# A change to a kernel

A Trainium2 kernel in raw Bass. Each change is traced through the code before it is run; then its result is given, and at the end why.

## The inputs

From the reference program:

~~~python
kernel_name = 'mk_gnn_ffn_d2_gnn_r16_7dde6c'
~~~

The reference program's inputs, by name, type and shape:

~~~text
x: float32 [3125, 256]
src: int32 [103125]
dst: int32 [103125]
edge_attr_8: float32 [103125, 8]
L0_gnn_W: float32 [256, 256]
L0_gnn_a_left: float32 [8, 32]
L0_gnn_a_right: float32 [8, 32]
L0_ffn_gate_w: float32 [256, 16]
L0_ffn_gate_b: float32 [16]
L0_ffn_w1: float32 [16, 256, 512]
L0_ffn_w2: float32 [16, 256, 512]
L0_ffn_w3: float32 [16, 512, 256]
L1_gnn_W1: float32 [256, 256]
L1_gnn_as1: float32 [256]
L1_gnn_ad1: float32 [256]
L1_gnn_b1: float32 [256]
L1_gnn_W2: float32 [256, 256]
L1_gnn_as2: float32 [256]
L1_gnn_ad2: float32 [256]
L1_gnn_b2: float32 [256]
L1_gnn_W3: float32 [256, 256]
L1_gnn_as3: float32 [256]
L1_gnn_ad3: float32 [256]
L1_gnn_b3: float32 [256]
L1_ffn_attention_mask: float32 [8, 1, 1, 256]
L1_ffn_wr: float32 [256, 1]
L1_ffn_br: float32 [1]
L1_ffn_w1: float32 [256, 1024]
L1_ffn_b1: float32 [1024]
L1_ffn_w2: float32 [1024, 256]
L1_ffn_b2: float32 [256]
~~~

## The kernel

This version passes the check below. Parts that the changes do not touch are left out, as marked.

~~~python
import numpy as np
import concourse.bass as bass
from concourse import mybir
from contextlib import ExitStack
F32 = mybir.dt.float32
BF16 = mybir.dt.bfloat16
I32 = mybir.dt.int32
ALU = mybir.AluOpType
ACT = mybir.ActivationFunctionType
AX = mybir.AxisListType
P = 128
N = 3125
D = 256
E = 103125
HEADS, CH = 8, 32
NB = -(-N // P)
# ... lines 17 to 19 left out
NS = SA * SC
# ... lines 21 to 30 left out
SLOPE = 0.2
PAD = 4000.0
BIG = 1024.0
NEG = -1.0e30
WQ, WPQ = 2, WIN // 2
def new_semaphore(nc, g, name):
    s = nc.alloc_semaphore(name)
    g["semaphores"][-1].append(s)
    return s
# ... lines 40 to 47 left out
    def __init__(self, eng, sem, base=0):
        self.eng, self.sem, self.base, self.n = eng, sem, base, 0
# ... lines 50 to 53 left out
    def wait(self):
        self.eng.wait_ge(self.sem, self.base + self.n)
# ... lines 56 to 58 left out
        sb = lambda n, s, d=F32: ctx.enter_context(nc.sbuf_tensor(n, s, d))
        sem = lambda n: new_semaphore(nc, g, n)
# ... lines 61 to 78 left out
        rows = sb("rows", [1, 4, WIN])
        zero = sb("zero_row", [1, WIN])
        psT = [ctx.enter_context(nc.psum_tensor(f"psT{i}", [P, 512], F32)) for i in range(2)]
        s_pad, s_in, s_ci, s_f, s_T, s_Tc, s_mm, s_mmd, s_mmb, s_v, s_w, s_wd, s_wr = (
            sem(n) for n in ("s_pad", "s_in", "s_ci", "s_f", "s_T", "s_Tc", "s_mm", "s_mmd", "s_mmb", "s_v",
                             "s_w", "s_wd", "s_wr"))
        full = (E // P) // P * P
        rest = E // P - full
        tail = E - (E // P) * P
        block = ctx.enter_context(nc.Block())
# ... lines 89 to 141 left out
                    nc.tensor.transpose(psT[n % 2][:, 0:r], ef[0:r, k, q, :], g["ident"][0:r, 0:r]).then_inc(s_T, 1)
# ... lines 143 to 215 left out
        sb = lambda n, s, d=F32: ctx.enter_context(nc.sbuf_tensor(n, s, d))
        sem = lambda n: new_semaphore(nc, g, n)
# ... lines 218 to 235 left out
        s_k, s_c, s_st, s_oh, s_used, s_xst, s_xoh, s_xused, s_log, s_mask = (
            sem(n) for n in ("s_k", "s_c", "s_stage", "s_onehots", "s_used", "s_xstage", "s_xonehots", "s_xused",
                             "s_log", "s_mask"))
        s_out = [sem(f"s_out{i}") for i in range(ROWS)]
        block = ctx.enter_context(nc.Block())
# ... lines 241 to 327 left out
        def _(pool):
            nc.gpsimd.iota(first[:, :], [[-P, WIN]], base=0, channel_multiplier=0,
                           allow_small_or_imprecise_dtypes=True).then_inc(s_c, 1)
# ... lines 331 to 369 left out
FULL = N // P
# ... lines 371 to 387 left out
PART = 5
NPART = NB // PART
EXTRA = N - FULL * P
assert NPART * PART == NB and EXTRA > 0
@phase
def node_phase(nc, g, name, xt, x_in=None, y=None, y_in=None, x_out=None, unit=False, xn_out=None, xn_store=None,
               gelu=False, layernorm=True, add_loops=False):
    with ExitStack() as ctx:
        sb = lambda n, s, d=F32: ctx.enter_context(nc.sbuf_tensor(f"{name}_{n}", s, d))
        sem = lambda n: new_semaphore(nc, g, f"{name}_{n}")
        ps = [ctx.enter_context(nc.psum_tensor(f"{name}_ps{i}", [P, 512], F32)) for i in range(4)]
        s_gelu, s_pad, s_sum, s_c, s_mv, s_sq, s_n, s_T, s_xt, s_out = (
            sem(n) for n in ("s_gelu", "s_pad", "s_sum", "s_c", "s_mv", "s_sq", "s_n", "s_T", "s_xt", "s_out"))
        s_in = [sem(f"s_in{i}") for i in range(NPART)]
# ... lines 402 to 404 left out
            xn = xn_out if xn_out is not None else sb("xn", [P, NB, D])
            st = sb("st", [P, NB, 6])
            mv = sb("mv", [P, NB, 2])
            rs = sb("rs", [P, 4, NB])
# ... lines 409 to 415 left out
        block = ctx.enter_context(nc.Block())
        sums = NPART if y is not None else 0
        if add_loops:
            @block.gpsimd
            def _(pool):
                pool.wait_ge(s_lexp, 1)
                nc.gpsimd.tensor_scalar(lv[:, 2, :], lv[:, 1, :], 1.0, None, ALU.add).then_inc(s_lone, 1)
                pool.wait_ge(s_lln, 1)
                nc.gpsimd.tensor_scalar(lv[:, 3, :], lv[:, 2, :], -1.0, None, ALU.mult).then_inc(s_lneg, 1)
# ... lines 425 to 468 left out
            def step(ins):
                c(ins)
                c.wait()
# ... lines 472 to 541 left out
def project_phase(nc, g, name, xt, hx, w, a_l, a_r, heads, w_is_out_in):
    R = D + 2 * heads
    with ExitStack() as ctx:
        sb = lambda n, s, d=F32: ctx.enter_context(nc.sbuf_tensor(f"{name}_{n}", s, d))
        sem = lambda n: new_semaphore(nc, g, f"{name}_{n}")
        wn = sb("wn", [P, 2, D])
        wT = sb("wT", [P, 2, D])
        A = sb("A", [P, 2, 2 * heads])
        wx = sb("wx", [P, 2, R])
# ... lines 551 to 556 left out
        s_le, s_z, s_a, s_w, s_T, s_Tc, s_A, s_wx, s_h, s_hc, s_l, s_lc, s_st = (
            sem(n) for n in ("s_le", "s_z", "s_a", "s_w", "s_T", "s_Tc", "s_A", "s_wx", "s_h", "s_hc", "s_l", "s_lc", "s_st"))
        block = ctx.enter_context(nc.Block())
# ... lines 560 to 580 left out
        def _(pe):
# ... lines 582 to 584 left out
                    last = nc.tensor.transpose(ps[k][:, m * P:(m + 1) * P], wn[:, m, k * P:(k + 1) * P], g["ident"][:, :])
# ... lines 586 to 594 left out
            for b in range(NB):
# ... lines 596 to 600 left out
                last.then_inc(s_h, 1)
            pe.wait_ge(s_le, 1)
            for j in range(NL):
                nc.tensor.transpose(psl[j % 2][0:LR, 0:P], le[:, j * LR:(j + 1) * LR], g["ident"][:, :]).then_inc(s_l, 1)
        @block.vector
        def _(dve):
            nc.vector.memset(A[:, :, :], 0.0).then_inc(s_z, 1)
            for k in range(2):
                dve.wait_ge(s_T, k + 1)
                nc.vector.tensor_copy(wT[:, k, :], ps[k][:, 0:D]).then_inc(s_Tc, 1)
            dve.wait_ge(s_Tc, 2)
            for k in range(2):
# ... lines 613 to 615 left out
                nc.vector.tensor_copy(wx[:, k, 0:D], io[:, k, :]).then_inc(s_wx, 1)
            for b in range(NB):
                dve.wait_ge(s_h, b + 1)
                nc.vector.tensor_copy(hx[:, b, :], ps[b % 4][:, 0:R]).then_inc(s_hc, 1)
        @block.scalar
        def _(act):
            act.wait_ge(s_hc, NB)
            nc.scalar.activation(le[:, :].rearrange("p (h b) -> p h b", b=NB),
                                 hx[:, :, D + heads:R].rearrange("p b h -> p h b"), ACT.Copy).then_inc(s_le, 1)
            for j in range(NL):
                act.wait_ge(s_l, j + 1)
                nc.scalar.activation(lr[:, 0, j, :], psl[j % 2][0:LR, 0:P], ACT.Copy)
                nc.scalar.activation(lr[:, 1, j, :], psl[j % 2][0:LR, 0:P], ACT.Copy, scale=SLOPE).then_inc(s_lc, 1)
TG = [7, 6, 6, 6]
# ... lines 630 to 865 stand in the diff
def heads_phase(nc, g, hx, y_dram):
    with ExitStack() as ctx:
        sb = lambda n, s, d=F32: ctx.enter_context(nc.sbuf_tensor(f"hd_{n}", s, d))
        sem = lambda n: new_semaphore(nc, g, f"hd_{n}")
        el = sb("el", [P, HG, 2, NS])
        sc = sb("scores", [P, 3, NS])
        mask = sb("mask", [P, 2, NS])
        pT = sb("probsT", [P, 2, 7 * P])
        nm = sb("negmax", [P, 3])
        den = sb("den", [P, 3, HG, 2])
        rden = sb("rden", [P, 3, HG])
        spare = sb("spare", [1, 1])
        oT = sb("sumsT", [P, HG, P])
        fold = sb("fold", [P, CH])
        y = sb("y_stage", [P, 3, P])
        psT = [ctx.enter_context(nc.psum_tensor(f"hd_psT{i}", [P, 1024], F32)) for i in range(2)]
        psO = [ctx.enter_context(nc.psum_tensor(f"hd_psO{i}", [P, 512], F32)) for i in range(3)]
        psY = ctx.enter_context(nc.psum_tensor("hd_psY", [P, 512], F32))
        names = ("s_leaky", "s_nm", "s_exp", "s_turned", "s_copied", "s_products", "s_sum", "s_rden", "s_y", "s_oT", "s_yT",
                 "s_slope", "s_fold")
        s_lk, s_nm, s_ex, s_T, s_ev, s_mm, s_sum, s_rd, s_y, s_oT, s_yT, s_sl, s_fold = (sem(n) for n in names)
        s_mask = [sem(f"s_mask{i}") for i in range(2)]
        s_store = [sem(f"s_store{i}") for i in range(3)]
        s_el = [sem(f"s_el{h}") for h in range(HG)]
        block = ctx.enter_context(nc.Block())
        BLOCKS = PASSES * NB
        UNITS = BLOCKS * HG
        CG = P // CH
        halves = (slice(0, CUT), slice(CUT, NS))
        def load_el(eng, q, h, i):
            rows = (g["el_dram"], g["el_slope_dram"])[i]
            eng.dma_start(el[:, h, i, :], rows[q * HG + h:q * HG + h + 1, 0:NS].broadcast_to([P, NS])).then_inc(s_el[h], 16)
# ... lines 898 to 911 left out
        def _(pool):
            for B in range(BLOCKS):
                q, b = B // NB, B % NB
                pool.wait_ge(s_y, B + 1)
                nc.gpsimd.dma_start(y_dram[b * P:(b + 1) * P, q * P:(q + 1) * P], y[:, B % 3, :]).then_inc(s_store[B % 3], 16)
            for i in range(3):
                pool.wait_ge(s_store[i], 16 * len(range(i, BLOCKS, 3)))
        @block.scalar
        def _(act):
            def exps(u, j):
                B, k = u // HG, u % HG
                if j == 0:
                    act.wait_ge(s_nm, u + 1)
                    if k == 0 and B >= 3:
                        act.wait_ge(s_y, B - 2)
                nc.scalar.activation(sc[:, u % 3, halves[j]], sc[:, u % 3, halves[j]], ACT.Exp, scale=-1.0,
                                     bias=nm[:, u % 3:u % 3 + 1], accum_out=den[:, B % 3, k, j:j + 1]).then_inc(s_ex, 1)
            def copy_out(u, gi):
                n = u * 4 + gi
                act.wait_ge(s_T, n + 1)
                if n >= 2:
                    act.wait_ge(s_mm, n - 1)
                w = TG[gi] * P
                nc.scalar.activation(pT[:, gi % 2, 0:w], psT[gi % 2][:, 0:w], ACT.Copy).then_inc(s_ev, 1)
            def slope_el(h):
                act.wait_ge(s_el[h], 16)
                nc.scalar.activation(el[:, h, 1, :], el[:, h, 0, :], ACT.Copy, scale=SLOPE).then_inc(s_sl, 1)
# ... lines 939 to 952 left out
            nc.vector.tensor_reduce(fold[:, :], g["ident"][:, :].rearrange("p (j c) -> p c j", c=CH), AX.X,
                                    ALU.add).then_inc(s_fold, 1)
# ... lines 955 to 974 left out
            def sums(B):
                i = B % 3
                dve.wait_ge(s_ex, (B + 1) * HG * 2)
                nc.vector.tensor_tensor(rden[:, i, :], den[:, i, :, 0], den[:, i, :, 1], ALU.add).then_inc(s_sum, 1)
                dve.wait_ge(s_sum, B + 1)
                nc.vector.reciprocal(rden[:, i, :], rden[:, i, :]).then_inc(s_rd, 1)
                dve.wait_ge(s_mm, (B + 1) * HG * 4)
                nc.vector.tensor_copy(oT[:, :, :].rearrange("p h n -> p (h n)"), psO[i][:, 0:HG * P]).then_inc(s_oT, 1)
# ... lines 983 to 1004 left out
        def _(pe):
            pe.wait_ge(s_fold, 1)
            def transposes(n):
# ... lines 1008 to 1012 left out
                for t in range(TG[gi]):
                    c0 = (T0[gi] + t) * P
                    r = min(P, NS - c0)
                    last = nc.tensor.transpose(psT[gi % 2][0:r, t * P:(t + 1) * P], sc[:, u % 3, c0:c0 + r], g["ident"][:, :])
                last.then_inc(s_T, 1)
            def products(n):
                u, gi = n // 4, n % 4
                B, h = u // HG, u % HG
                pe.wait_ge(s_ev, n + 1)
                if gi == 0 and h == 0 and B >= 3:
                    pe.wait_ge(s_y, B - 2)
                c0 = (B // NB * HG + h) * CH
                for t in range(TG[gi]):
                    tt = T0[gi] + t
                    r = min(P, NS - tt * P)
                    cg = tt % CG
                    last = nc.tensor.matmul(psO[B % 3][cg * CH:(cg + 1) * CH, h * P:(h + 1) * P], hx[0:r, tt, c0:c0 + CH],
                                            pT[0:r, gi % 2, t * P:(t + 1) * P], start=tt < CG, stop=tt >= sum(TG) - CG)
                last.then_inc(s_mm, 1)
            def transpose_sums(B):
                pe.wait_ge(s_oT, B + 1)
                for h in range(HG):
                    last = nc.tensor.matmul(psY[:, h * CH:(h + 1) * CH], oT[:, h, :], fold[:, :], start=True, stop=True)
                last.then_inc(s_yT, 1)
            transposes(0)
            for n in range(UNITS * 4):
                if n + 1 < UNITS * 4:
                    transposes(n + 1)
                products(n)
# ... lines 1042 to 1047 stand in the diff
HALF = CT * P // 2
assert NCH * CT == NB and HALF <= 512
HB = HID // P
NT = (2 * N + XE * (P - 1)) // P
assert NT % 2 == 0
NPAIR = NT // 2
@phase
def router_phase(nc, g, xt, tok, wgt, tile_e, spare, a):
    with ExitStack() as ctx:
        sb = lambda n, s, d=F32: ctx.enter_context(nc.sbuf_tensor(f"rt_{n}", s, d))
        sem = lambda n: new_semaphore(nc, g, f"rt_{n}")
# ... lines 1059 to 1061 left out
        pr = sb("probs", [P, NB, XE])
# ... lines 1063 to 1072 left out
        before = sb("before", [P, P])
        floor = sb("tile_floor", [P, XE, NB])
        full = sb("tile_used", [P, XE, NB])
# ... lines 1076 to 1099 left out
        s_in, s_io, s_l, s_c, s_z, s_e, s_one, s_hot, s_rank, s_zero, s_clear, s_sel, s_inv = (
            sem(n) for n in ("s_in", "s_io", "s_l", "s_c", "s_z", "s_e", "s_one", "s_hot", "s_rank", "s_zero", "s_clear",
                             "s_selectors", "s_inverse"))
        block = ctx.enter_context(nc.Block())
        rows = lambda b: P if b < FULL else EXTRA
# ... lines 1105 to 1159 left out
        def _(act):
            act.wait_ge(s_z, 1)
            nc.scalar.activation(lg[:, :, :], lg[:, :, :], ACT.Exp).then_inc(s_e, 1)
# ... lines 1163 to 1167 left out
            def step(ins):
                c(ins)
                c.wait()
# ... lines 1171 to 1242 left out
def moe_phase(nc, g, tile_e, tok, wgt, xn_rows, x_rows, a):
    with ExitStack() as ctx:
        sb = lambda n, s, d=F32: ctx.enter_context(nc.sbuf_tensor(f"moe_{n}", s, d))
        sem = lambda n: new_semaphore(nc, g, f"moe_{n}")
# ... lines 1247 to 1249 left out
        xT = sb("xT", [P, 2, 2, P])
# ... lines 1251 to 1255 left out
        psT = ctx.enter_context(nc.psum_tensor("moe_ps_hT", [P, 512], F32))
        psx = ctx.enter_context(nc.psum_tensor("moe_ps_xT", [P, 512], F32))
        pso = [ctx.enter_context(nc.psum_tensor(f"moe_o{i}", [P, 512], F32)) for i in range(2)]
        s_w = [sem(f"s_w{i}") for i in range(4)]
        s_x = [sem(f"s_x{i}") for i in range(2)]
        s_st = sem("s_added")
        s_ready, s_xt, s_xc, s_h1, s_h2, s_sil, s_hid, s_ht, s_hc, s_o, s_y = (
            sem(n) for n in ("s_weights", "s_x_transposed", "s_x_copied", "s_h1", "s_h2", "s_silu", "s_hidden",
                             "s_h_transposed", "s_h_copied", "s_out", "s_y"))
        block = ctx.enter_context(nc.Block())
        ident = g["ident"]
# ... lines 1267 to 1317 left out
            def transpose_x(t, s):
                pe.wait_ge(s_x[s], t * 8 + (16 - 8 * s))
                for k in range(2):
                    last = nc.tensor.transpose(psx[:, k * P:(k + 1) * P], x[:, s, k * P:(k + 1) * P], ident[:, :])
                last.then_inc(s_xt, 1)
            def products(out, s, e, i, done):
                for k in range(2):
                    last = nc.tensor.matmul(out[:, :], xT[:, s, k, :], line(w12[:, bass.ds(e, 1), i, k, :]),
                                            start=k == 0, stop=k == 1)
                last.then_inc(done, 1)
# ... lines 1328 to 1368 left out
            def copy_h(t):
                act.wait_ge(s_ht, t + 1)
                if not first(t, 1):
                    act.wait_ge(s_o, t)
                nc.scalar.activation(hT[:, :, :].rearrange("p m n -> p (m n)"), psT[:, :], ACT.Copy).then_inc(s_hc, 1)
            def step(t, s):
                act.wait_ge(s_h1, t + 1)
                if not first(t, 2):
                    act.wait_ge(s_ht, t - 1)
                nc.scalar.activation(hid[:, s, :], ps1[:, :], ACT.Silu).then_inc(s_sil, 1)
                if not first(t, 1):
                    copy_h(t - 1)
# ... lines 1381 to 1384 left out
            def copy_x(t, s):
                dve.wait_ge(s_xt, t + 1)
                nc.vector.tensor_copy(xT[:, s, :, :].rearrange("p k n -> p (k n)"), psx[:, 0:2 * P]).then_inc(s_xc, 1)
# ... lines 1388 to 1392 left out
            def step(t, s):
                dve.wait_ge(s_sil, t + 1)
                dve.wait_ge(s_h2, t + 1)
                nc.vector.tensor_tensor(hid[:, s, :], hid[:, s, :], ps2[:, :], ALU.mult).then_inc(s_hid, 1)
                if not final(t, 1):
                    copy_x(t + 1, 1 - s)
                if not first(t, 1):
                    copy_y(t - 1, 1 - s)
# ... lines 1401 to 1408 left out
def mod_phase(nc, g, xt, xn, ff, a, x3, out):
    with ExitStack() as ctx:
        sb = lambda n, s, d=F32: ctx.enter_context(nc.sbuf_tensor(f"mod_{n}", s, d))
        sem = lambda n: new_semaphore(nc, g, f"mod_{n}")
# ... lines 1413 to 1433 left out
        (s_wr, s_in, s_k, s_w, s_wt, s_wd, s_row, s_res, s_sum, s_h, s_hid, s_o, s_ff, s_c, s_y1, s_y2, s_st) = (
            sem(n) for n in names)
        block = ctx.enter_context(nc.Block())
# ... lines 1437 to 1565 left out
def program(nc, a, out):
    g = {"semaphores": []}
    with ExitStack() as ctx:
        sb = lambda n, s, d=F32: ctx.enter_context(nc.sbuf_tensor(n, s, d))
        dram = lambda n, s: nc.dram_tensor(n, s, F32).ap()
# ... lines 1571 to 1577 left out
        x1 = dram("x1", [NP + P, D])
        xn1 = dram("xn1_dram", [NP + P, D])
        x3 = dram("x3", [N, D])
        g["ident"] = sb("ident", [P, P])
# ... lines 1582 to 1589 left out
        y_dram = dram("y_dram", [NP, D])
        with ExitStack() as s:
            hx = s.enter_context(nc.sbuf_tensor("hx0", [P, NB, D + 2 * HEADS], F32))
            with ExitStack() as s2:
                xt = s2.enter_context(nc.sbuf_tensor("xt0", [P, 2, NP], F32))
                node_phase(nc, g, "n0", xt, x_in=a["x"], add_loops=True)
                project_phase(nc, g, "p0", xt, hx, a["L0_gnn_W"], a["L0_gnn_a_left"], a["L0_gnn_a_right"], HEADS, True)
            heads_phase(nc, g, hx, y_dram)
        tok = sb("slot_token", [P, NT], I32)
        wgt = sb("slot_gate", [P, NT])
        tile_e = sb("tile_expert", [1, NT], I32)
        with ExitStack() as s:
            xt = s.enter_context(nc.sbuf_tensor("xt1", [P, 2, NP], F32))
            with nc.sbuf_tensor("y1", [P, NB, D], F32) as y:
# ... lines 1604 to 1618 stand in the diff
_INS = ["x", "src", "dst", "L0_gnn_W", "L0_gnn_a_left", "L0_gnn_a_right", "L0_ffn_gate_w", "L0_ffn_gate_b", "L0_ffn_w1",
        "L0_ffn_w2", "L0_ffn_w3", "L1_gnn_W1", "L1_gnn_as1", "L1_gnn_ad1", "L1_gnn_b1", "L1_gnn_W2", "L1_gnn_as2",
        "L1_gnn_ad2", "L1_gnn_b2", "L1_gnn_W3", "L1_gnn_as3", "L1_gnn_ad3", "L1_gnn_b3", "L1_ffn_wr", "L1_ffn_br",
        "L1_ffn_w1", "L1_ffn_b1", "L1_ffn_w2", "L1_ffn_b2"]
def kernel(**inputs):
# ... lines 1624 to 1635 left out
~~~

## The check

Each version is built for the chip and then run in the instruction-level simulator with its race detector on. The run must end, and the outputs must be finite and agree with the reference within bounds. A version can fail by a data race, a semaphore race, a deadlock, NaN or inf, wrong values, a read of memory that it has not written, or a refusal by the build. The simulator fills memory that was never written with NaN and refuses most reads of bytes that still belong to an earlier tile. The race detector takes semaphore waits and drains, with what follows from them, as order. Queue order serves between TensorE's matmuls and transposes, except in the row-tile case below; on another engine it does not order a compute instruction's write after an earlier compute instruction's read, whatever the distance. It also counts as data races, when nothing orders them, two engines on one PSUM bank and 32-partition quadrant, reads included; two matmuls from different row tiles of one tiling mode into one bank and quadrant; and two Pool instructions in which different Q7 cores both read or both write the same 16 partitions, the cores being counted from each operand's start partition. A wait on an engine's compute instruction covers its earlier compute instructions. Most reads of SBUF or PSUM bytes last written under another tensor's name are refused, padding included.

## Change 1, to the kernel above

~~~diff
--- before.py
+++ after.py
@@ -630,236 +630,6 @@
 T0 = [sum(TG[:i]) for i in range(4)]
 CUT = T0[2] * P
 assert sum(TG) * P >= NS > (sum(TG) - 1) * P
-@phase
-def attention_phase(nc, g, name, hx, y, heads, h0, H, body, bias=None, y_dram=None):
-    HC = D // heads
-    W = H * HC
-    CG = P // HC if H > 1 else 1
-    assert H == 1 or W == P
-    MS = 2 if H > 1 else 3
-    assert body % 3 == 0 and body % MS == 0
-    with ExitStack() as ctx:
-        sb = lambda n, s, d=F32: ctx.enter_context(nc.sbuf_tensor(f"{name}_{n}", s, d))
-        sem = lambda n: new_semaphore(nc, g, f"{name}_{n}")
-        el = sb("el", [P, H, 2, NS])
-        sc = sb("scores", [P, 3, NS])
-        mask = sb("mask", [P, MS, NS])
-        pT = sb("probsT", [P, 2, 7 * P])
-        nm = sb("negmax", [P, 3])
-        den = sb("den", [P, 3, H, 2])
-        rden = sb("rden", [P, 3, H])
-        spare = sb("spare", [1, 1])
-        bb = sb("bias", [P, D]) if bias is not None else None
-        has = sb("has_edge", [P, NB]) if bias is not None else None
-        psT = [ctx.enter_context(nc.psum_tensor(f"{name}_psT{i}", [P, 1024], F32)) for i in range(2)]
-        psO = [ctx.enter_context(nc.psum_tensor(f"{name}_psO{i}", [P, 512], F32)) for i in range(3)]
-        if H > 1:
-            oT = sb("sumsT", [P, H, P])
-            fold = sb("fold", [P, HC])
-            psY = ctx.enter_context(nc.psum_tensor(f"{name}_psY", [P, 512], F32))
-        s_oT, s_yT, s_sl, s_fold = sem("s_oT"), sem("s_yT"), sem("s_slope_el"), sem("s_fold")
-        names = ("s_leaky", "s_nm", "s_ex", "s_T", "s_ev", "s_mm", "s_sum", "s_rd", "s_has",
-                 "s_y", "s_bias")
-        s_lk, s_nm, s_ex, s_T, s_ev, s_mm, s_sum, s_rd, s_has, s_y, s_bias = (
-            sem(n) for n in names)
-        s_mask = [sem(f"s_mask{i}") for i in range(body)]
-        s_store, s_free = sem("s_store"), sem("s_free")
-        s_el = [sem(f"s_el{h}") for h in range(H)]
-        block = ctx.enter_context(nc.Block())
-        LOOP = (NB - (1 if H > 1 else 2)) // body
-        T_CREDIT, EV_CREDIT, MM_CREDIT, Y_CREDIT, NM_CREDIT = 12, 2, 2, 3, MS * H
-        halves = (slice(0, CUT), slice(CUT, NS))
-        def bodies(eng, emit):
-            with eng.Fori(0, LOOP) as i:
-                emit(i * body, body, False)
-            emit(LOOP * body, NB - LOOP * body, True)
-        def col(t, b, c):
-            return t[:, bass.ds(b, 1), c:c + 1].rearrange("p o c -> p (o c)")
-        def load_el(eng, h):
-            eng.dma_start(el[:, h, 0, :], g["el_dram"][h0 + h:h0 + h + 1, 0:NS].broadcast_to([P, NS])).then_inc(s_el[h], 16)
-        @block.sync
-        def _(sp):
-            load_el(sp, 0)
-            if bias is not None:
-                sp.dma_start(bb[:, :], bias.rearrange("(o n) -> o n", o=1).broadcast_to([P, D])).then_inc(s_bias, 16)
-            def emit(b, n, last):
-                for i in range(n):
-                    sp.wait_ge(s_nm, (b + i) * H + H)
-                    sp.dma_start(mask[:, i % MS, :],
-                                 g["mask_dram"][bass.ds((b + i) * P, P), :]).then_inc(s_mask[i % body], 16)
-            bodies(sp, emit)
-        if y_dram is not None:
-            @block.gpsimd
-            def _(pool):
-                pool.sem_inc(s_free, 3)
-                def emit(b, n, last):
-                    for i in range(n):
-                        pool.wait_ge(s_y, b + (i + 1 + Y_CREDIT))
-                        nc.gpsimd.dma_start(y_dram[bass.ds((b + i) * P, P), h0 * HC:h0 * HC + W], y[:, i % 3, :]).then_inc(s_store, 16)
-                        pool.wait_ge(s_store, (b + i) * 16 + 16)
-                        pool.sem_inc(s_free, 1)
-                bodies(pool, emit)
-        @block.scalar
-        def _(act):
-            def exps(b, k, j):
-                if j == 0:
-                    act.wait_ge(s_nm, b * H + (k + 1 + NM_CREDIT))
-                    if k % H == 0:
-                        act.wait_ge(s_y, b + (k // H + 1))
-                nc.scalar.activation(sc[:, k % 3, halves[j]], sc[:, k % 3, halves[j]], ACT.Exp, scale=-1.0,
-                                     bias=nm[:, k % 3:k % 3 + 1], accum_out=den[:, k // H % 3, k % H, j:j + 1]).then_inc(s_ex, 1)
-            def copy_out(b, k, gi):
-                n = (b * H + k) * 4 + gi
-                act.wait_ge(s_T, n + (T_CREDIT + 1))
-                act.wait_ge(s_mm, n + (MM_CREDIT - 1))
-                w = TG[gi] * P
-                nc.scalar.activation(pT[:, gi % 2, 0:w], psT[gi % 2][:, 0:w], ACT.Copy).then_inc(s_ev, 1)
-            def emit(b, n, last):
-                U = n * H
-                for k in range(U):
-                    for gi in range(4):
-                        copy_out(b, k, gi)
-                        if gi % 2 == 1 and (not last or k + 1 < U):
-                            exps(b, k + 1, gi // 2)
-            def slope_el(h):
-                act.wait_ge(s_el[h], 16)
-                nc.scalar.activation(el[:, h, 1, :], el[:, h, 0, :], ACT.Copy, scale=SLOPE).then_inc(s_sl, 1)
-            slope_el(0)
-            for h in range(1, H):
-                load_el(act, h)
-            exps(0, 0, 0)
-            exps(0, 0, 1)
-            for h in range(1, H):
-                slope_el(h)
-            bodies(act, emit)
-        @block.vector
-        def _(dve):
-            dve.sem_inc(s_y, Y_CREDIT)
-            dve.sem_inc(s_nm, NM_CREDIT)
-            if H > 1:
-                nc.vector.tensor_reduce(fold[:, :], g["ident"][:, :].rearrange("p (j c) -> p c j", c=HC), AX.X,
-                                        ALU.add).then_inc(s_fold, 1)
-            if bias is not None:
-                dve.wait_ge(s_bias, 16)
-            def maxima(b, k):
-                u = b * H + k
-                c = k % 3
-                if k % H == 0:
-                    i = k // H
-                    dve.wait_ge(s_mask[i % body], (b // body + i // body) * 16 + 16 if isinstance(b, int)
-                                else b // body * 16 + (i // body * 16 + 16))
-                if k < H:
-                    dve.wait_ge(s_sl, k + 1)
-                dve.wait_ge(s_T, u * 4 + (T_CREDIT - 8))
-                nc.vector.scalar_tensor_tensor(sc[:, c, :], el[:, k % H, 0, :], col(hx, b + k // H, D + h0 + k % H),
-                                               el[:, k % H, 1, :], ALU.subtract, ALU.min).then_inc(s_lk, 1)
-                dve.wait_ge(s_lk, u + 1)
-                nc.vector.memset(spare[:, :], 0.0)
-                nc.vector.tensor_tensor_reduce(out=sc[:, c, :], in0=sc[:, c, :], in1=mask[:, k // H % MS, :],
-                                               scale=1.0, scalar=3.0e38, op0=ALU.add, op1=ALU.min,
-                                               accum_out=nm[:, c:c + 1]).then_inc(s_nm, 1)
-                if bias is not None:
-                    dve.wait_ge(s_nm, u + (NM_CREDIT + 1))
-                    nc.vector.tensor_scalar(has[:, bass.ds(b + k, 1)], nm[:, c:c + 1], -NEG / 2, None, ALU.is_lt)
-            def sums(b, k):
-                blk = b + k // H
-                i = k // H % 3
-                dve.wait_ge(s_ex, (b * H + k) * 2 + 2)
-                nc.vector.tensor_tensor(rden[:, i, :], den[:, i, :, 0], den[:, i, :, 1], ALU.add).then_inc(s_sum, 1)
-                dve.wait_ge(s_sum, blk + 1)
-                nc.vector.reciprocal(rden[:, i, :], rden[:, i, :]).then_inc(s_rd, 1)
-                dve.wait_ge(s_rd, blk + 1)
-                if bias is not None:
-                    nc.vector.tensor_tensor(rden[:, i, :], rden[:, i, :], has[:, bass.ds(blk, 1)], ALU.mult).then_inc(s_has, 1)
-                    dve.wait_ge(s_has, blk + 1)
-                dve.wait_ge(s_mm, (b * H + k) * 4 + (4 + MM_CREDIT))
-                if y_dram is not None:
-                    dve.wait_ge(s_free, blk + 1)
-                if H > 1:
-                    nc.vector.tensor_copy(oT[:, :, :].rearrange("p h n -> p (h n)"), psO[i][:, 0:H * P]).then_inc(s_oT, 1)
-            def rows(b, k):
-                blk = b + k // H
-                i = k // H % 3
-                if H > 1:
-                    dve.wait_ge(s_yT, blk + 1)
-                o = y[:, bass.ds(blk, 1), :] if y_dram is None else y[:, i:i + 1, :]
-                if bias is None:
-                    nc.vector.tensor_tensor(o.rearrange("p o (h c) -> p (o h) c", h=H),
-                                            psY[:, 0:W].rearrange("p (h c) -> p h c", h=H),
-                                            rden[:, i, :].rearrange("p (h o) -> p h o", o=1).broadcast_to([P, H, HC]),
-                                            ALU.mult).then_inc(s_y, 1)
-                else:
-                    nc.vector.scalar_tensor_tensor(o.rearrange("p o c -> p (o c)"), psO[i][:, 0:D], rden[:, i, 0:1],
-                                                   bb[:, :], ALU.mult, ALU.add).then_inc(s_y, 1)
-            def emit(b, n, last):
-                U = n * H
-                for k in range(U):
-                    if not last or k + 2 < U:
-                        maxima(b, k + 2)
-                    if k == U - 1 or H == 1:
-                        sums(b, k)
-                        rows(b, k)
-                    elif k and k % H == 0:
-                        sums(b, k - 1)
-                    elif k > H and k % H == 1:
-                        rows(b, k - 2)
-            maxima(0, 0)
-            maxima(0, 1)
-            bodies(dve, emit)
-        @block.tensor
-        def _(pe):
-            if H > 1:
-                pe.wait_ge(s_fold, 1)
-            pe.sem_inc(s_T, T_CREDIT)
-            pe.sem_inc(s_mm, MM_CREDIT)
-            pe.sem_inc(s_ev, EV_CREDIT)
-            def transposes(b, n):
-                k, gi = n // 4, n % 4
-                if gi % 2 == 0:
-                    pe.wait_ge(s_ex, (b * H + k) * 2 + (gi // 2 + 1))
-                pe.wait_ge(s_ev, b * H * 4 + (n + EV_CREDIT - 1))
-                for t in range(TG[gi]):
-                    c0 = (T0[gi] + t) * P
-                    r = min(P, NS - c0)
-                    last = nc.tensor.transpose(psT[gi % 2][0:r, t * P:(t + 1) * P], sc[:, k % 3, c0:c0 + r], g["ident"][:, :])
-                last.then_inc(s_T, 1)
-            def products(b, n):
-                k, gi = n // 4, n % 4
-                pe.wait_ge(s_ev, b * H * 4 + (n + EV_CREDIT + 1))
-                if gi == 0 and k % H == 0:
-                    pe.wait_ge(s_y, b + (k // H + 1))
-                h = k % H
-                c0 = (h0 + h) * HC
-                for t in range(TG[gi]):
-                    tt = T0[gi] + t
-                    r = min(P, NS - tt * P)
-                    probs, feats = pT[0:r, gi % 2, t * P:(t + 1) * P], hx[0:r, tt, c0:c0 + HC]
-                    if H > 1:
-                        cg = tt % CG
-                        last = nc.tensor.matmul(psO[k // H % 3][cg * HC:(cg + 1) * HC, h * P:(h + 1) * P], feats, probs,
-                                                start=tt < CG, stop=tt >= sum(TG) - CG)
-                    else:
-                        last = nc.tensor.matmul(psO[k % 3][:, 0:D], probs, feats, start=tt == 0, stop=tt == sum(TG) - 1)
-                last.then_inc(s_mm, 1)
-            def transpose_sums(b, blk):
-                pe.wait_ge(s_oT, b + (blk + 1))
-                for h in range(H):
-                    last = nc.tensor.matmul(psY[:, h * HC:(h + 1) * HC], oT[:, h, :], fold[:, :], start=True, stop=True)
-                last.then_inc(s_yT, 1)
-            def emit(b, n, last):
-                G = n * H * 4
-                for i in range(G):
-                    if not last or i + 1 < G:
-                        transposes(b, i + 1)
-                    products(b, i)
-                    k = i // 4
-                    if H > 1 and i % 4 == 3:
-                        if k and k % H == 0:
-                            transpose_sums(b, k // H - 1)
-                        if k == n * H - 1:
-                            transpose_sums(b, n - 1)
-            transposes(0, 0)
-            bodies(pe, emit)
 HG = P // CH
 PASSES = HEADS // HG
 @phase
@@ -1042,6 +812,378 @@
                 if n % (4 * HG) == 3 and n > 4 * HG:
                     transpose_sums(n // (4 * HG) - 1)
             transpose_sums(BLOCKS - 1)
+R1 = D + 2
+LAYERS = 3
+@phase
+def node_project_phase(nc, g, x_in, wx, hx, el, a):
+    with ExitStack() as ctx:
+        sb = lambda n, s, d=F32: ctx.enter_context(nc.sbuf_tensor(f"np_{n}", s, d))
+        sem = lambda n: new_semaphore(nc, g, f"np_{n}")
+        x = sb("x", [P, NB, D])
+        xn = sb("xn", [P, NB, D])
+        st = sb("st", [P, NB, 6])
+        mv = sb("mv", [P, NB, 2])
+        rs = sb("rs", [P, 4, NB])
+        xT = sb("xT", [P, 2, 2, P])
+        av = sb("a", [P, LAYERS, 2, 2])
+        wT = sb("wT", [P, 2, D])
+        psX = [ctx.enter_context(nc.psum_tensor(f"np_x{i}", [P, 512], F32)) for i in range(2)]
+        psH = [ctx.enter_context(nc.psum_tensor(f"np_h{i}", [P, 512], F32)) for i in range(2)]
+        psW = [ctx.enter_context(nc.psum_tensor(f"np_w{i}", [P, 512], F32)) for i in range(2)]
+        psE = ctx.enter_context(nc.psum_tensor("np_e", [P, 512], F32))
+        names = ("s_pad", "s_c", "s_mv", "s_sqrt", "s_n", "s_xT", "s_xc", "s_h", "s_hc", "s_e", "s_ec",
+                 "s_wT", "s_wTc", "s_wa", "s_wx", "s_w", "s_a")
+        (s_pad, s_c, s_mv, s_sq, s_n, s_xT, s_xc, s_h, s_hc, s_e, s_ec, s_wT, s_wTc, s_wa, s_wx, s_w, s_a) = (
+            sem(n) for n in names)
+        s_in = [sem(f"s_in{i}") for i in range(NPART)]
+        block = ctx.enter_context(nc.Block())
+        @block.sync
+        def _(sp):
+            for p in range(NPART):
+                b = p * PART
+                full = min(PART, FULL - b)
+                sp.dma_start(x[:, b:b + full, :],
+                             x_in[b * P:(b + full) * P, :].rearrange("(b p) f -> p b f", p=P)).then_inc(s_in[p], 16)
+                if full < PART:
+                    sp.wait_ge(s_pad, 1)
+                    sp.dma_start(x[0:EXTRA, FULL, :], x_in[FULL * P:N, :]).then_inc(s_in[p], 16)
+            for l in range(LAYERS):
+                sp.dma_start(wx[l][:, :, 0:D], a[f"L1_gnn_W{l + 1}"].rearrange("(k p) n -> p k n", p=P)).then_inc(s_w, 16)
+                for i, n in enumerate(("as", "ad")):
+                    sp.dma_start(av[:, l, :, i:i + 1], a[f"L1_gnn_{n}{l + 1}"].rearrange("(k p o) -> p k o", p=P, o=1),
+                                 allow_slow_non_contiguous=True).then_inc(s_a, 16)
+        @block.vector
+        def _(dve):
+            c = Chain(dve, s_c)
+            def step(ins):
+                c(ins)
+                c.wait()
+            nc.vector.memset(x[:, FULL, :], 0.0).then_inc(s_pad, 1)
+            for p in range(NPART):
+                dve.wait_ge(s_in[p], 16 if p < NPART - 1 else 32)
+                for b in range(p * PART, (p + 1) * PART):
+                    c(nc.vector.bn_stats(st[:, b, :], x[:, b, :]))
+                c.wait()
+                for b in range(p * PART, (p + 1) * PART):
+                    c(nc.vector.bn_aggr(mv[:, b, :], st[:, b, :]))
+            c.wait()
+            nc.vector.tensor_scalar(rs[:, 0, :], mv[:, :, 1], 1e-5, None, ALU.add).then_inc(s_mv, 1)
+            dve.wait_ge(s_sq, 1)
+            step(nc.vector.reciprocal(rs[:, 1, :], rs[:, 1, :]))
+            step(nc.vector.tensor_tensor(rs[:, 2, :], mv[:, :, 1], rs[:, 1, :], ALU.mult))
+            step(nc.vector.tensor_tensor(rs[:, 2, :], rs[:, 2, :], rs[:, 1, :], ALU.mult))
+            nc.vector.tensor_scalar(rs[:, 0, :], rs[:, 2, :], 0.0, 1e-8, ALU.is_equal, ALU.mult).then_inc(s_mv, 1)
+            dve.wait_ge(s_sq, 2)
+            dve.wait_ge(s_mv, 2)
+            step(nc.vector.tensor_tensor(rs[:, 3, :], rs[:, 3, :], rs[:, 0, :], ALU.add))
+            step(nc.vector.reciprocal(rs[:, 3, :], rs[:, 3, :]))
+            step(nc.vector.tensor_tensor(rs[:, 1, :], rs[:, 1, :], rs[:, 3, :], ALU.mult))
+            def copy_h(b):
+                dve.wait_ge(s_h, b + 1)
+                nc.vector.tensor_copy(hx[:, b, :], psH[b % 2][:, 0:R1]).then_inc(s_hc, 1)
+            for b in range(NB):
+                nc.vector.tensor_scalar(xn[:, b, :], x[:, b, :], mv[:, b, 0:1], rs[:, 1, b:b + 1],
+                                        ALU.subtract, ALU.mult).then_inc(s_n, 1)
+                if b >= 4:
+                    copy_h(b - 4)
+            for b in range(NB - 4, NB):
+                copy_h(b)
+        @block.scalar
+        def _(act):
+            for l in range(LAYERS):
+                for k in range(2):
+                    act.wait_ge(s_wT, 2 * l + k + 1)
+                    if l:
+                        act.wait_ge(s_wa, 2 * l)
+                    nc.scalar.activation(wT[:, k, :], psW[k][:, 0:D], ACT.Copy).then_inc(s_wTc, 1)
+                for k in range(2):
+                    act.wait_ge(s_wa, 2 * l + k + 1)
+                    nc.scalar.activation(wx[l][:, k, D:D + 1], psW[k][:, D + 1:D + 2], ACT.Copy, scale=1.0 - SLOPE).then_inc(s_wx, 1)
+                    nc.scalar.activation(wx[l][:, k, D + 1:R1], psW[k][:, D:D + 1], ACT.Copy, scale=-1.0).then_inc(s_wx, 1)
+            act.wait_ge(s_mv, 1)
+            nc.scalar.activation(rs[:, 1, :], rs[:, 0, :], ACT.Sqrt).then_inc(s_sq, 1)
+            act.wait_ge(s_mv, 2)
+            nc.scalar.activation(rs[:, 3, :], rs[:, 2, :], ACT.Sqrt, scale=float(D)).then_inc(s_sq, 1)
+            def copy_x(b):
+                act.wait_ge(s_xT, b + 1)
+                if b >= 2:
+                    act.wait_ge(s_h, b - 1)
+                nc.scalar.activation(xT[:, b % 2, :, :].rearrange("p k n -> p (k n)"), psX[b % 2][:, 0:2 * P],
+                                     ACT.Copy).then_inc(s_xc, 1)
+            def copy_el(b):
+                act.wait_ge(s_e, b + 1)
+                w = min(P, NS - b * P)
+                e = psE[:, b % 2 * P:b % 2 * P + w]
+                nc.scalar.activation(el[:, 0, b * P:b * P + w], e, ACT.Copy)
+                nc.scalar.activation(el[:, 1, b * P:b * P + w], e, ACT.Copy, scale=SLOPE).then_inc(s_ec, 1)
+            for b in range(NB):
+                copy_x(b)
+                if b >= 3:
+                    copy_el(b - 3)
+            for b in range(NB - 3, NB):
+                copy_el(b)
+        @block.tensor
+        def _(pe):
+            for l in range(LAYERS):
+                pe.wait_ge(s_w, 16 * (l + 1))
+                if l:
+                    pe.wait_ge(s_wx, 4 * l)
+                for k in range(2):
+                    for m in range(2):
+                        last = nc.tensor.transpose(psW[k][:, m * P:(m + 1) * P], wx[l][:, m, k * P:(k + 1) * P], g["ident"][:, :])
+                    last.then_inc(s_wT, 1)
+                pe.wait_ge(s_wTc, 2 * l + 2)
+                pe.wait_ge(s_a, 32 * (l + 1))
+                for k in range(2):
+                    for m in range(2):
+                        last = nc.tensor.matmul(psW[k][:, D:D + 2], wT[:, m, k * P:(k + 1) * P], av[:, l, m, :],
+                                                start=m == 0, stop=m == 1)
+                    last.then_inc(s_wa, 1)
+            pe.wait_ge(s_wx, 4)
+            def transpose_x(b):
+                pe.wait_ge(s_n, b + 1)
+                if b >= 2:
+                    pe.wait_ge(s_xc, b - 1)
+                for k in range(2):
+                    last = nc.tensor.transpose(psX[b % 2][:, k * P:(k + 1) * P], xn[:, b, k * P:(k + 1) * P], g["ident"][:, :])
+                last.then_inc(s_xT, 1)
+            def project(b):
+                pe.wait_ge(s_xc, b + 1)
+                if b >= 2:
+                    pe.wait_ge(s_hc, b - 1)
+                for k in range(2):
+                    last = nc.tensor.matmul(psH[b % 2][:, 0:R1], xT[:, b % 2, k, :], wx[0][:, k, :], start=k == 0, stop=k == 1)
+                last.then_inc(s_h, 1)
+            def spread_el(b):
+                pe.wait_ge(s_hc, b + 1)
+                if b >= 2:
+                    pe.wait_ge(s_ec, b - 1)
+                nc.tensor.matmul(psE[:, b % 2 * P:(b % 2 + 1) * P], hx[:, b, D + 1:R1].broadcast_to([P, P]), g["ident"][:, :],
+                                 start=True, stop=True).then_inc(s_e, 1)
+            for b in range(NB + 2):
+                if b < NB:
+                    transpose_x(b)
+                if 1 <= b <= NB:
+                    project(b - 1)
+                if b >= 2:
+                    spread_el(b - 2)
+@phase
+def layers_phase(nc, g, wx, hx, el, y_last, a):
+    with ExitStack() as ctx:
+        sb = lambda n, s, d=F32: ctx.enter_context(nc.sbuf_tensor(f"ly_{n}", s, d))
+        sem = lambda n: new_semaphore(nc, g, f"ly_{n}")
+        sc = sb("scores", [P, 3, NS])
+        mask = sb("mask", [P, 2, NS])
+        pT = sb("probsT", [P, 2, 7 * P])
+        yb = sb("y", [P, 2, D])
+        xT = sb("xT", [P, 2, P])
+        bb = sb("bias", [P, LAYERS, D])
+        nm = sb("negmax", [P, 3])
+        den = sb("den", [P, 3, 2])
+        rden = sb("rden", [P, 3])
+        has = sb("has_edge", [P, 3])
+        spare = sb("spare", [1, 1])
+        psT = [ctx.enter_context(nc.psum_tensor(f"ly_psT{i}", [P, 1024], F32)) for i in range(2)]
+        psO = [ctx.enter_context(nc.psum_tensor(f"ly_psO{i}", [P, 512], F32)) for i in range(2)]
+        psX = ctx.enter_context(nc.psum_tensor("ly_psX", [P, 512], F32))
+        psH = ctx.enter_context(nc.psum_tensor("ly_psH", [P, 512], F32))
+        names = ("s_bias", "s_leaky", "s_nm", "s_has", "s_exp", "s_turned", "s_copied", "s_products", "s_sum", "s_rden",
+                 "s_y", "s_gelu", "s_xT", "s_xc", "s_h", "s_hc", "s_e", "s_ec")
+        (s_bias, s_lk, s_nm, s_has, s_ex, s_T, s_ev, s_mm, s_sum, s_rd, s_y, s_g, s_xT, s_xc, s_h, s_hc, s_e, s_ec) = (
+            sem(n) for n in names)
+        s_mask = [sem(f"s_mask{i}") for i in range(2)]
+        block = ctx.enter_context(nc.Block())
+        halves = (slice(0, CUT), slice(CUT, NS))
+        BLOCKS = LAYERS * NB
+        @block.sync
+        def _(sp):
+            for B in range(BLOCKS):
+                if B >= 2:
+                    sp.wait_ge(s_nm, B - 1)
+                b = B % NB
+                sp.dma_start(mask[:, B % 2, :], g["mask_dram"][b * P:(b + 1) * P, :]).then_inc(s_mask[B % 2], 16)
+                if B == 1:
+                    for l in range(LAYERS):
+                        sp.dma_start(bb[:, l, :], a[f"L1_gnn_b{l + 1}"].rearrange("(o n) -> o n", o=1).broadcast_to([P, D])).then_inc(s_bias, 16)
+        @block.vector
+        def _(dve):
+            def maxima(B):
+                l, b, c = B // NB, B % NB, B % 3
+                dve.wait_ge(s_mask[B % 2], 16 * (B // 2) + 16)
+                if b == 0 and l:
+                    dve.wait_ge(s_ec, l * NB)
+                if B >= 3:
+                    dve.wait_ge(s_T, 4 * (B - 2))
+                nc.vector.scalar_tensor_tensor(sc[:, c, :], el[l % 2][:, 0, :], hx[l % 2][:, b, D:D + 1], el[l % 2][:, 1, :],
+                                               ALU.subtract, ALU.min).then_inc(s_lk, 1)
+                dve.wait_ge(s_lk, B + 1)
+                nc.vector.memset(spare[:, :], 0.0)
+                nc.vector.tensor_tensor_reduce(out=sc[:, c, :], in0=sc[:, c, :], in1=mask[:, B % 2, :],
+                                               scale=1.0, scalar=3.0e38, op0=ALU.add, op1=ALU.min,
+                                               accum_out=nm[:, c:c + 1]).then_inc(s_nm, 1)
+                dve.wait_ge(s_nm, B + 1)
+                nc.vector.tensor_scalar(has[:, c:c + 1], nm[:, c:c + 1], -NEG / 2, None, ALU.is_lt).then_inc(s_has, 1)
+            def sums(B):
+                c = B % 3
+                dve.wait_ge(s_ex, 2 * B + 2)
+                nc.vector.tensor_tensor(rden[:, c:c + 1], den[:, c, 0:1], den[:, c, 1:2], ALU.add).then_inc(s_sum, 1)
+                dve.wait_ge(s_sum, B + 1)
+                nc.vector.reciprocal(rden[:, c:c + 1], rden[:, c:c + 1]).then_inc(s_rd, 1)
+                dve.wait_ge(s_rd, 2 * B + 1)
+                dve.wait_ge(s_has, B + 1)
+                nc.vector.tensor_tensor(rden[:, c:c + 1], rden[:, c:c + 1], has[:, c:c + 1], ALU.mult).then_inc(s_rd, 1)
+            def rows(B):
+                l, b, c = B // NB, B % NB, B % 3
+                if B == 0:
+                    dve.wait_ge(s_bias, 16 * LAYERS)
+                dve.wait_ge(s_rd, 2 * B + 2)
+                dve.wait_ge(s_mm, 4 * B + 4)
+                if l < LAYERS - 1:
+                    out = yb[:, B % 2, :]
+                    if B >= 2:
+                        dve.wait_ge(s_xT, B - 1)
+                else:
+                    out = y_last[:, b, :]
+                nc.vector.scalar_tensor_tensor(out, psO[B % 2][:, 0:D], rden[:, c:c + 1], bb[:, l, :],
+                                               ALU.mult, ALU.add).then_inc(s_y, 1)
+            def copy_x(B):
+                dve.wait_ge(s_xT, B + 1)
+                if B:
+                    dve.wait_ge(s_h, B)
+                nc.vector.tensor_copy(xT[:, :, :].rearrange("p k n -> p (k n)"), psX[:, 0:2 * P]).then_inc(s_xc, 1)
+            def copy_h(B):
+                l, b = B // NB, B % NB
+                dve.wait_ge(s_h, B + 1)
+                nc.vector.tensor_copy(hx[1 - l % 2][:, b, :], psH[:, 0:R1]).then_inc(s_hc, 1)
+            def copy_el(B):
+                l, b = B // NB, B % NB
+                w = min(P, NS - b * P)
+                dve.wait_ge(s_e, B + 1)
+                e = psX[:, 2 * P:2 * P + w]
+                nc.vector.tensor_copy(el[1 - l % 2][:, 0, b * P:b * P + w], e)
+                nc.vector.tensor_scalar(el[1 - l % 2][:, 1, b * P:b * P + w], e, SLOPE, None, ALU.mult).then_inc(s_ec, 1)
+            for l in range(LAYERS):
+                following = l < LAYERS - 1
+                B0 = l * NB
+                maxima(B0)
+                maxima(B0 + 1)
+                for b in range(NB):
+                    if b + 2 < NB:
+                        maxima(B0 + b + 2)
+                    if following and b >= 2:
+                        copy_el(B0 + b - 2)
+                    if following and b >= 1:
+                        copy_x(B0 + b - 1)
+                    sums(B0 + b)
+                    rows(B0 + b)
+                    if following and b >= 1:
+                        copy_h(B0 + b - 1)
+                if following:
+                    copy_el(B0 + NB - 2)
+                    copy_x(B0 + NB - 1)
+                    copy_h(B0 + NB - 1)
+                    copy_el(B0 + NB - 1)
+        @block.scalar
+        def _(act):
+            def exps(B, j):
+                c = B % 3
+                if j == 0:
+                    act.wait_ge(s_nm, B + 1)
+                    if B >= 3:
+                        act.wait_ge(s_y, B - 2)
+                nc.scalar.activation(sc[:, c, halves[j]], sc[:, c, halves[j]], ACT.Exp, scale=-1.0,
+                                     bias=nm[:, c:c + 1], accum_out=den[:, c, j:j + 1]).then_inc(s_ex, 1)
+            def copy_out(B, gi):
+                n = B * 4 + gi
+                act.wait_ge(s_T, n + 1)
+                if n >= 2:
+                    act.wait_ge(s_mm, n - 1)
+                w = TG[gi] * P
+                nc.scalar.activation(pT[:, gi % 2, 0:w], psT[gi % 2][:, 0:w], ACT.Copy).then_inc(s_ev, 1)
+            def gelu(B):
+                act.wait_ge(s_y, B + 1)
+                nc.scalar.activation(yb[:, B % 2, :], yb[:, B % 2, :], ACT.Gelu).then_inc(s_g, 1)
+            for l in range(LAYERS):
+                following = l < LAYERS - 1
+                B0 = l * NB
+                exps(B0, 0)
+                exps(B0, 1)
+                for b in range(NB):
+                    for gi in range(4):
+                        copy_out(B0 + b, gi)
+                        if gi % 2 == 1 and b + 1 < NB:
+                            exps(B0 + b + 1, gi // 2)
+                        if gi == 1 and following and b >= 1:
+                            gelu(B0 + b - 1)
+                if following:
+                    gelu(B0 + NB - 1)
+        @block.tensor
+        def _(pe):
+            def transposes(n):
+                B, gi = n // 4, n % 4
+                if gi % 2 == 0:
+                    pe.wait_ge(s_ex, 2 * B + gi // 2 + 1)
+                if n >= 2:
+                    pe.wait_ge(s_ev, n - 1)
+                for t in range(TG[gi]):
+                    c0 = (T0[gi] + t) * P
+                    r = min(P, NS - c0)
+                    last = nc.tensor.transpose(psT[gi % 2][0:r, t * P:(t + 1) * P], sc[:, B % 3, c0:c0 + r], g["ident"][:, :])
+                last.then_inc(s_T, 1)
+            def products(n):
+                B, gi = n // 4, n % 4
+                pe.wait_ge(s_ev, n + 1)
+                if gi == 0 and B >= 2:
+                    pe.wait_ge(s_y, B - 1)
+                for t in range(TG[gi]):
+                    tt = T0[gi] + t
+                    r = min(P, NS - tt * P)
+                    last = nc.tensor.matmul(psO[B % 2][:, 0:D], pT[0:r, gi % 2, t * P:(t + 1) * P], hx[B // NB % 2][0:r, tt, 0:D],
+                                            start=tt == 0, stop=tt == sum(TG) - 1)
+                last.then_inc(s_mm, 1)
+            def transpose_x(B):
+                pe.wait_ge(s_g, B + 1)
+                if B:
+                    pe.wait_ge(s_xc, B)
+                for k in range(2):
+                    last = nc.tensor.transpose(psX[:, k * P:(k + 1) * P], yb[:, B % 2, k * P:(k + 1) * P], g["ident"][:, :])
+                last.then_inc(s_xT, 1)
+            def project(B):
+                l = B // NB
+                pe.wait_ge(s_xc, B + 1)
+                if B:
+                    pe.wait_ge(s_hc, B)
+                for k in range(2):
+                    last = nc.tensor.matmul(psH[:, 0:R1], xT[:, k, :], wx[l + 1][:, k, :], start=k == 0, stop=k == 1)
+                last.then_inc(s_h, 1)
+            def spread_el(B):
+                l, b = B // NB, B % NB
+                pe.wait_ge(s_hc, B + 1)
+                if B:
+                    pe.wait_ge(s_ec, B)
+                nc.tensor.matmul(psX[:, 2 * P:3 * P], hx[1 - l % 2][:, b, D + 1:R1].broadcast_to([P, P]), g["ident"][:, :],
+                                 start=True, stop=True).then_inc(s_e, 1)
+            for l in range(LAYERS):
+                following = l < LAYERS - 1
+                B0 = l * NB
+                transposes(B0 * 4)
+                for b in range(NB):
+                    for gi in range(4):
+                        n = (B0 + b) * 4 + gi
+                        if n + 1 < (B0 + NB) * 4:
+                            transposes(n + 1)
+                        products(n)
+                        if following and gi == 0 and b >= 2:
+                            spread_el(B0 + b - 2)
+                        if following and gi == 2 and b >= 1:
+                            transpose_x(B0 + b - 1)
+                        if following and gi == 3 and b >= 1:
+                            project(B0 + b - 1)
+                if following:
+                    spread_el(B0 + NB - 2)
+                    transpose_x(B0 + NB - 1)
+                    project(B0 + NB - 1)
+                    spread_el(B0 + NB - 1)
 XE, HID = 16, 512
 CT = 5
 NCH = NB // CT
@@ -1604,15 +1746,16 @@
                 node_phase(nc, g, "n1", xt, x_in=a["x"], y=y, y_in=y_dram, x_out=x1, xn_store=xn1)
             router_phase(nc, g, xt, tok, wgt, tile_e, (x1, xn1), a)
         moe_phase(nc, g, tile_e, tok, wgt, xn1, x1, a)
-        y = sb("y", [P, NB, D])
+        hxb = sb("hx_b", [P, NB, R1])
+        y = hxb[:, :, 0:D]
+        with ExitStack() as s:
+            sbl = lambda n, sh: s.enter_context(nc.sbuf_tensor(n, sh, F32))
+            hxa = sbl("hx_a", [P, NB, R1])
+            el = [sbl(f"el_{i}", [P, 2, NS]) for i in range(2)]
+            wx = [sbl(f"wx_{l}", [P, 2, R1]) for l in range(LAYERS)]
+            node_project_phase(nc, g, x1, wx, hxa, el[0], a)
+            layers_phase(nc, g, wx, (hxa, hxb), el, y, a)
         xt = sb("xt", [P, 2, NP])
-        node_phase(nc, g, "n2", xt, x_in=x1, unit=True)
-        for l in (1, 2, 3):
-            if l > 1:
-                node_phase(nc, g, f"n2{l}", xt, y=y, gelu=True, layernorm=False)
-            with nc.sbuf_tensor(f"hx{l}", [P, NB, D + 2], F32) as hx:
-                project_phase(nc, g, f"p{l}", xt, hx, a[f"L1_gnn_W{l}"], a[f"L1_gnn_as{l}"], a[f"L1_gnn_ad{l}"], 1, False)
-                attention_phase(nc, g, f"a{l}", hx, y, 1, 0, 1, 3, bias=a[f"L1_gnn_b{l}"])
         xn = sb("xn3", [P, NB, D])
         node_phase(nc, g, "n3", xt, x_in=x1, y=y, gelu=True, x_out=x3, xn_out=xn)
         mod_phase(nc, g, xt, xn, y, a, x3, out)
~~~

### Trace

1. The hunks, in the diff's order.
 - Lines 630 onward remove `attention_phase`; its one caller goes in the last hunk.
 - After `heads_phase`, `node_project_phase` is added: SBUF `x, xn, st, mv, rs, xT, a, wT`; PSUM `psX` x2, `psH` x2, `psW` x2, `psE`; 17 semaphores plus `s_in` x5.
 - Then `layers_phase` is added: `scores, mask, probsT, y, xT, bias` and small tiles; PSUM `psT` x2 (two banks each), `psO` x2, `psX`, `psH`; 18 semaphores plus `s_mask` x2.
 - In `program`, `y` becomes a view of `hx_b`, with `hx_a`, `el_0/1` and `wx_0..2` scoped around the two phases. `node_phase` "n2" and the three-layer loop go.

2. Removal. `attention_phase` was used only by the removed loop, since layer 0 calls `heads_phase`. No printed name dangles: `T0`, `CUT`, `TG`, `HG` and `PASSES` remain.

3. Space. Each new PSUM tile of [P,512] F32 is one 2 KiB bank. `node_project_phase` takes 7 banks; `layers_phase` takes 4 + 2 + 1 + 1 = 8, which fits exactly. SBUF per partition in `layers_phase`: hx_a and hx_b 51.6 KB, el about 50 KB, wx 6.2 KB, scores 37.5 KB, mask 25 KB, pT 7.2 KB, small ones about 6 KB, near 184 KB plus globals. The globals are partly unprinted, so the total cannot be formed. Nothing printed shows an overflow.

4. Loads in `node_project_phase`. The sync queue issues, for l = 0, 1, 2, `sp.dma_start(wx[l][:, :, 0:D], ...).then_inc(s_w, 16)` and two DMAs `.then_inc(s_a, 16)`. No wait stands between these nine DMAs. The only wait on that queue, `sp.wait_ge(s_pad, 1)`, precedes all of them. So W1, W2 and W3 can all be in flight on `s_w`, and six DMAs on `s_a`.

5. Question: does the reader tell them apart? PE executes `pe.wait_ge(s_w, 16 * (l + 1))`: 16 for l = 0, 32 for l = 1, 48 for l = 2. Final value 48. The value 16 can be formed by W1 alone, by W2 alone, or by parts of several. The Trainium skill (DMA: Bandwidth & Descriptors) says completion is not FIFO per issuing engine, and that two in-flight DMAs sharing one semaphore let an intermediate wait pass before the earlier has landed. Only the wait at 48 is unambiguous.

6. Could PE progress hold back W2's issue? SP never waits on `s_wT`, `s_wa` or `s_wx`. Nothing orders W2's increment after the wait at 16. The same holds for `pe.wait_ge(s_a, 32 * (l + 1))`: 32 of 96 can come from any two of six. By contrast `s_in` has one semaphore per part, waited at its full total (16, or 32 for the last). This is a semaphore race at the first instruction PE executes in the phase, and the transpose behind it may read `wx[0]` before W1 landed.

7. `psW`. Transposes fill columns 0:256 of bank k, and ACT copies after `s_wT`. PE writes columns 256:258 only after `pe.wait_ge(s_wTc, 2 * l + 2)`. For l = 1, PE waits `s_wx` at 4, after both ACT reads of layer 0. ACT rewrites `wT` for l = 1 after `act.wait_ge(s_wa, 2 * l)`, value 2. These banks are ordered.

8. `psX` and `psH` there alternate by b. `transpose_x(2)` waits `s_xc` at 1, `project(2)` waits `s_hc` at 1, and `copy_x(2)` waits `s_h` at 1. Reuse is closed by those lines.

9. `psE` is one bank, halved by `b % 2`. PE iteration 3 runs `transpose_x(3)`, `project(2)`, `spread_el(1)`; the last waits `s_hc` >= 2 and no `s_ec`, since b = 1. ACT runs `copy_el(0)` after `copy_x(3)`. Of ACT, `project(2)` needs only `s_xc` >= 3, so ACT may still be reading columns 0:128 while PE writes 128:256. In the middle, `spread_el(12)` waits `s_ec` >= 11, which covers copy_el(10), while copy_el(11) follows copy_x(14). PE has required only copy_x(13). One bank, all quadrants, two engines unordered: a second fault, a bank race.

10. `layers_phase`, `psX`. At b = 2 PE does `spread_el(0)` after gi 0, then `transpose_x(1)` after gi 2. The latter waits `s_g` >= 2 and `s_xc` >= 1. Those imply DVE's rows(1) and copy_x(0), both in DVE iteration 1. `s_ev` >= 11 implies exps(3,0), which needs `s_nm` >= 4, so maxima(3), also in iteration 1. `copy_el(0)` stands in DVE iteration 2 after maxima(4). Its read of columns 256:384 is thus unordered with the PE write of 0:256 in the same bank. This is a third fault, again a bank race.

11. The other direction: `spread_el(1)` waits `s_hc` >= 2, and copy_h(1) follows copy_x(1) on DVE, so that read has completed. `psO[B % 2]` reuse waits `s_y` >= B - 1, covering rows(B - 2). `psH` reuse waits `s_hc` >= B.

12. Masks in `layers_phase`: DMA B waits `s_nm` >= B - 1, so maxima(B - 2) has passed its own mask wait at the same slot, and only one DMA per slot is in flight. `s_bias` is waited only at its total of 48. Both are unambiguous, so step 5's fault is confined to `s_w` and `s_a`.

13. Deadlock check at the layer end. PE runs spread_el(23), transpose_x(24), project(24), spread_el(24). DVE runs copy_el(23), copy_x(24), copy_h(24), copy_el(24), and ACT gives gelu(24). Each wait has its producer earlier, and layer 1 `maxima(25)` waits `s_ec` >= 25, which is reached.

14. Weighing. Steps 5 and 6 are met at PE's first wait in the first new phase, and are ambiguous on every schedule. The bank races of steps 9 and 10 come later in program order. The forecast is that a semaphore race on `s_w` is reported first, with the `psE` bank race as the nearest alternative.

Verdict before the run: it fails with a semaphore race (chance of passing: 4 in 100).

### Result

The version failed with a semaphore race.

~~~text
SemaphoreRace: PE (I-45453) waits for semaphore $115 np_s_w >= 16, which can be met by SP (I-45097) (incremented it to 16) and also by SP (I-45103) (incremented it to 48): on hardware the wait may pass after either.
~~~

## Trying a fix

Steps 5 and 6 found it: PE's `np_s_w >= 16` can be met by SP I-45097, W1's load, or I-45103, W3's, whose increment made 48. `s_a` shares it, so both waits take full totals, 48 and 96. The bank races of steps 9 and 10 need `s_ec` waits.

~~~diff
--- before.py
+++ after.py
@@ -926,5 +926,5 @@
         def _(pe):
             for l in range(LAYERS):
-                pe.wait_ge(s_w, 16 * (l + 1))
+                pe.wait_ge(s_w, 16 * LAYERS)
                 if l:
                     pe.wait_ge(s_wx, 4 * l)
@@ -934,5 +934,5 @@
                     last.then_inc(s_wT, 1)
                 pe.wait_ge(s_wTc, 2 * l + 2)
-                pe.wait_ge(s_a, 32 * (l + 1))
+                pe.wait_ge(s_a, 32 * LAYERS)
                 for k in range(2):
                     for m in range(2):
@@ -957,6 +957,6 @@
             def spread_el(b):
                 pe.wait_ge(s_hc, b + 1)
-                if b >= 2:
-                    pe.wait_ge(s_ec, b - 1)
+                if b:
+                    pe.wait_ge(s_ec, b)
                 nc.tensor.matmul(psE[:, b % 2 * P:(b % 2 + 1) * P], hx[:, b, D + 1:R1].broadcast_to([P, P]), g["ident"][:, :],
                                  start=True, stop=True).then_inc(s_e, 1)
@@ -1146,4 +1146,5 @@
                 if B:
                     pe.wait_ge(s_xc, B)
+                    pe.wait_ge(s_ec, B)
                 for k in range(2):
                     last = nc.tensor.transpose(psX[:, k * P:(k + 1) * P], yb[:, B % 2, k * P:(k + 1) * P], g["ident"][:, :])
~~~

At 48 and 96 every load has counted, and SP waits on nothing from PE. Before `spread_el(b)`, ACT can reach `copy_el(b - 1)` because `transpose_x(b + 2)` and `project(b)` are already issued. In `layers_phase`, DVE's `copy_el(B - 1)` precedes `copy_x(B)` and needs only the earlier `spread_el(B - 1)`. Neither wait closes a cycle, and no space is added. What remains is a hidden fault or wrong values through left-out code that takes the strided `y`. Chance of passing: 82 in 100.

The patched version passed the check.

The run confirms that the patched version passes; it was not run on a chip. The totals cure the race, but add more order than needed: layer 0's transposes wait for all three weight loads, and its matmuls for the six `s_a` loads as well. The `psE` wait is needed, because both halves lie in one bank. No run tested the bank waits alone. "`transpose_x(b + 2)` and `project(b)` are already issued" fails for b = 23 and 24, which have no such transpose. "needs only" omits DVE's earlier queue work.

## Why change 1 failed

The message and the Trainium skill (DMA: Bandwidth & Descriptors) give the rule: DMA completion is not FIFO per issuing engine, so when several loads are issued on one semaphore with no wait between them, only a count that needs every increment in flight shows that a given load has landed. Before the change each `project_phase` took a single `w`, so none of its calls loaded three layers' weights.

A chip would be harmed too: the wait can pass before W1 has landed, and the transpose of `wx[0]` then reads stale bytes.

The trace in hindsight. The forecast was right. Steps 4 to 6 decided it, and they hold. The failing run did not report `s_a`; the patched version waits at its total as well.

No run reported the bank races of steps 9 and 10. Recounted, both stand in the failing code, and the patched version closes both with waits on `s_ec`. Step 3 left space open because of unprinted globals; both versions were built and reached the simulator, so the tiles fit.

To carry over. When a phase issues several DMAs on one semaphore with no wait between them, check every consumer's wait value: only the full total of what can be in flight is unambiguous, so loads needed at different times need a semaphore each, or a later load must be issued only after the wait for the earlier one, or after the earlier one's full count. Waiting for the total is also safe, at the price of more order.
